# A change to a kernel

A Trainium2 kernel in raw Bass. Each change is traced through the code before it is run; then its result is given, and at the end why.

## The inputs

The reference program's inputs, by name, type and shape:

~~~text
x: float32 [4, 512, 256]
cond_1024: float32 [4, 256]
L0_cond_adaln_mamba_w: float32 [256, 768]
L0_cond_adaln_mamba_b: float32 [768]
L0_cond_adaln_mlp_w: float32 [256, 768]
L0_cond_adaln_mlp_b: float32 [768]
L0_cond_mlp_w1: float32 [256, 512]
L0_cond_mlp_w2: float32 [256, 512]
L0_cond_mlp_w3: float32 [512, 256]
L0_cond_fwd_in_w: float32 [256, 1024]
L0_cond_fwd_xproj_w: float32 [512, 640]
L0_cond_fwd_dt_bias: float32 [512]
L0_cond_fwd_A_log: float32 [512, 64]
L0_cond_fwd_D: float32 [512]
L0_cond_fwd_out_w: float32 [512, 256]
L0_cond_bwd_in_w: float32 [256, 1024]
L0_cond_bwd_xproj_w: float32 [512, 640]
L0_cond_bwd_dt_bias: float32 [512]
L0_cond_bwd_A_log: float32 [512, 64]
L0_cond_bwd_D: float32 [512]
L0_cond_bwd_out_w: float32 [512, 256]
L1_cond_mat_qkv_w: float32 [768, 256]
L1_cond_q_bias: float32 [256]
L1_cond_v_bias: float32 [256]
L1_cond_scale_mul: float32 [1, 16, 1, 1]
L1_cond_proj_w: float32 [256, 256]
L1_cond_proj_b: float32 [256]
L1_cond_ada_w: float32 [1536, 256]
L1_cond_ada_b: float32 [1536]
L1_cond_fc1_w: float32 [1024, 256]
L1_cond_fc1_b: float32 [1024]
L1_cond_fc2_w: float32 [256, 1024]
L1_cond_fc2_b: float32 [256]
~~~

## The kernel

This version passes the check below. Parts that the changes do not touch are left out, as marked.

~~~python
from contextlib import ExitStack
import concourse.bass as bass
from concourse import mybir
F32 = mybir.dt.float32
BF16 = mybir.dt.bfloat16
ALU = mybir.AluOpType
ACT = mybir.ActivationFunctionType
AX = mybir.AxisListType
P = 128
B = 4
L = 512
D = 256
DI = 512
NS = 64
HID = 512
FF = 1024
H = 16
HD = D // H
TT = L // P
KD = D // P
KI = DI // P
KH = HID // P
KF = FF // P
LANE = 32
HG = P // LANE
NG = H // HG
# ... lines 27 to 33 stand in the diff
PERIODS = UNITS // HG
S_PERIODS = (UNITS - LEAD) // S_STEP
Q_MAX_PERIOD = {HG * g - 2: g for g in range(1, NG)}
LANES_PERIOD = {HG * (g + 1) + 1: g for g in range(NG - 1)}
# ... lines 38 to 42 left out
HALF = ROWS // 2
SLOTS = 2
# ... lines 45 to 51 stand in the diff
DT_CAP = 30.0
IN_AT = (0, 1, 2, 4, 5, 6, 8, 9, 10, 12, 13, 14, 16, 17, 18, 20)
# ... lines 54 to 73 left out
EPS_MAMBA = 1e-5
EPS_LN = 1e-6
EPS_NORM = 1e-12
MAX_SCALE_MUL = 4.605170185988092
SHIFT, SCALE = 0, 1
GATE_MAMBA, GATE_MLP, GAMMA1, GAMMA2 = range(4)
Q_BIAS, V_BIAS, PROJ_B, FC2_B = range(4)
# ... lines 81 to 103 left out
def build(nc, inp, out):
    ctx = ExitStack()
    with ctx:
        def sb(name, shape, dtype=F32):
            return ctx.enter_context(nc.sbuf_tensor(name, shape, dtype))
        def sem(name):
            return ctx.enter_context(nc.semaphore(name))
        ident = sb("ident", [P, P])
# ... lines 112 to 114 left out
        mod = sb("mod", [P, 4, 2, KD, B])
        gate = sb("gate", [P, 4, D])
# ... lines 117 to 120 left out
        fc2_w = xproj_w[:].rearrange("p k n -> p (k n)")[:, 0:KF * D].rearrange("p (k d) -> p k d", d=D)
# ... lines 122 to 128 left out
        out_w = sb("out_w", [P, 2, KI, D])
        w3 = sb("w3", [P, KH, D])
        qkv_w = sb("qkv_w", [P, KD, 3 * D])
# ... lines 132 to 138 stand in the diff
        x_ahead = sb("x_ahead", [P, TT, D])
        stats = sb("stats", [P, TT, 6])
        mean_var = sb("mean_var", [P, TT, 2])
        var_eps = sb("var_eps", [P, TT])
        std = sb("std", [P, TT])
        rstd = sb("rstd", [P, TT])
        x_norm = sb("x_norm", [P, TT, D])
# ... lines 146 to 151 left out
        x_ssm, x_mlp = [part[:, 2 * i:2 * i + 2, :].rearrange("p r l -> p (r l)").rearrange("p (t d) -> p t d", d=D) for i in range(2)]
        x_att = x_ssm
# ... lines 154 to 165 left out
        y_chan = states[:, :, :].rearrange("p (a k) l -> p a k l", a=2)
# ... lines 167 to 172 left out
        gated = x_norm
        after_inflow = inflow_tok[:].rearrange("p a t c -> p (a t) c")
        qk = after_inflow[:, 0:TT, :]
        h_t = after_inflow[:, TT:TT + KD, :]
        qk_sq = state[:, :, :]
        v_ones = silu_z[:, 1, :, :].rearrange("p k (h e) -> p k h e", e=LANE)
        qk_pad = decay[:, :, :].rearrange("p r l -> p (r l)").rearrange("p (t g c) -> p t g c", t=TT, g=2 * NG)
        norm_sq = sb("norm_sq", [P, TT, 2 * H])
        norm = norm_sq
        norm_max = norm_sq
        norm_inv = sb("norm_inv", [P, TT, 2 * H])
        q_t = dt[:, 1, :, :]
        k_t = dtx_tok[:, 1, :, :]
        probs_t = [y_gated[:, i // KI, i % KI, :] for i in range(2 * KI)] + [states[:, KI + i, :] for i in range(KI)]
        o_lanes = c_rows[:].rearrange("p a j l -> p (a j) l")
# ... lines 188 to 194 stand in the diff
        banks = [ctx.enter_context(nc.psum_tensor(f"bank{i}", [P, 512], F32))[:] for i in range(8)]
        guest = banks[GUEST_BANK:GUEST_BANK + 2]
# ... lines 197 to 207 left out
        in_loaded = sem("in_loaded")
        out_stored = sem("out_stored")
# ... lines 210 to 215 stand in the diff
        a_exp_done = sem("a_exp_done")
        a_ready = sem("a_ready")
        cap_ready = sem("cap_ready")
        q_scale_ready = sem("q_scale_ready")
# ... lines 220 to 224 left out
        ln_stat = sem("ln_stat")
        ln_aggr = sem("ln_aggr")
        ln_var = sem("ln_var")
        ln_std = sem("ln_std")
        ln_rstd = sem("ln_rstd")
# ... lines 230 to 235 stand in the diff
        ahead_var = sem("ahead_var")
        ahead_power = sem("ahead_power")
# ... lines 238 to 265 left out
        y_ready = sem("y_ready")
        y_turned = sem("y_turned")
# ... lines 268 to 291 stand in the diff
        q_max_ready = sem("q_max_ready")
        scores_t_mm = sem("scores_t_mm")
# ... lines 294 to 307 left out
        home = dict(cond=cond[:], mod_w=mod_w, mod_b=mod_b[:], gate_w=gate_w, gate_b=gate_b, dt_b=dt_b[:], a_log=a_log[:],
                    d_skip=d_skip[:], out_w=out_w[:], w3=w3[:], qkv_w=qkv_w[:], row_b=row_b[:], scale_mul=scale_mul[:],
                    proj_w=proj_w[:], fc1_b=fc1_b[:])
        ROW_INPUTS = ("gate_b", "row_b", "scale_mul")
        def load(eng, name, signal):
            src = inp[name].partition_broadcast(P) if name in ROW_INPUTS else inp[name]
            if name == "scale_mul":
                src = inp[name][0, :].partition_broadcast(P)
            eng.dma_start(home[name], src).then_inc(signal, 16)
        RES = 4
        x_of = [x_in, x_ssm, x_mlp, x_att, x_out]
# ... lines 319 to 335 left out
        def _(sp):
# ... lines 337 to 375 left out
            def batch(b, last):
                for r in range(0, BATCH_ROWS, HALF):
# ... lines 378 to 390 left out
                    if at == 24 and (d == 0 or not last):
                        sp.wait_ge(in_mm, (b * 2 + d + 2) * 2 * KI)
                    if at in (24, 26):
                        if d == 0 and not last:
                            load_in(0, (at - 24) // HALF)
                        elif (d == 0) == last:
                            load_fc1((at - 24) // HALF)
                    if at == 54 and (d == 0 or not last):
                        sp.wait_ge(b_tok_mm, b * 2 + d + 2)
# ... lines 400 to 403 left out
                sp.wait_ge(mlp_mm, (b + 1) * 2 * KH)
                sp.dma_start(fc2_w, inp["fc2_w"]).then_inc(fc2_loaded, 16)
                if not last:
                    sp.wait_ge(lanes_turned, (b + 1) * NG)
# ... lines 408 to 417 stand in the diff
            sp.wait_ge(out_stored, 16 * (B + 1))
        @block.gpsimd
        def _(pool):
            pool.memset(ident[:], 0.0).then_inc(ident_zero, 1)
            pool.wait_ge(ident_zero, 1)
            pool.affine_select(out=ident[:], in_=ident[:], compare_op=ALU.not_equal, fill=1.0, base=0,
                               pattern=[[-1, P]], channel_multiplier=1).then_inc(ident_ready, 1)
            pool.wait_ge(ident_ready, 1)
            pool.wait_ge(ssm_loaded, 16 * len(SSM))
            for d in range(2):
# ... lines 428 to 433 stand in the diff
            def prepare(n, d, s):
                if s in DTX_AT:
                    k = DTX_AT.index(s)
                    pool.wait_ge(dt_ready, n * KI + k + 1)
                    pool.tensor_tensor(dtx[:, k, :], dt[:, d, k, :], xs[:, k, :], ALU.mult).then_inc(dtx_ready, 1)
            def look_ahead(b, s):
                if s == AHEAD_POWER_AT:
                    pool.wait_ge(ahead_var, b + 1)
                    pool.tensor_tensor(rstd[:], var_eps[:], minus_half[:].to_broadcast([P, TT]), ALU.pow).then_inc(ahead_power, 1)
# ... lines 443 to 454 left out
            def batch(b, last):
# ... lines 456 to 463 left out
                pool.memset(qk_pad[:], 0.0).then_inc(pads_zero, 1)
                pool.wait_ge(pads_zero, b + 1)
                key_lanes = qk_pad[:, :, NG:2 * NG, :].rearrange("p t g (h e) -> p t (g h) e", e=LANE)
# ... lines 467 to 473 stand in the diff
        @block.scalar
        def _(act):
            act.wait_ge(first_loaded, 16 * len(FIRST))
            act.activation(silu_cond[:], cond[:], ACT.Silu).then_inc(cond_ready, 1)
# ... lines 478 to 491 stand in the diff
            def prepare(n, d, s):
# ... lines 493 to 500 left out
                if s in DT_EXP_AT:
# ... lines 502 to 505 left out
                    act.activation(part[:, k, :], part[:, k, :], ACT.Exp).then_inc(dt_exp, 1)
# ... lines 507 to 519 left out
            def look_ahead(b, s):
                if s == AHEAD_SHIFT_AT[1]:
                    act.wait_ge(ahead_turned, (b + 1) * KD)
                    act.activation(h_ssm[:, 1, :], guest[0], ACT.Identity, bias=mod[:, 0, SHIFT, 1, b:b + 1],
                                   scale=mod[:, 0, SCALE, 1, b:b + 1]).then_inc(h_high_ready, 1)
            def feed_scan(b, r):
# ... lines 526 to 535 left out
                act.activation(b_diag[:, r % SLOTS, :], ident[:], ACT.Copy,
                               scale=b_tok[:, d, TT - 1, s:s + 1]).then_inc(inflow_tok_ready, 1)
                for k in range(KI):
                    act.wait_ge(scanned, (row - SLOTS) * KI + k + 1 + TILE_CREDIT)
                    act.activation(decay[:, r % SLOTS * KI + k, :], dt[:, d, k, :], ACT.Exp,
                                   scale=a_neg[:, d, k, s:s + 1]).then_inc(decay_ready, 1)
# ... lines 542 to 546 left out
            def batch(b, last):
# ... lines 548 to 556 left out
                for k in range(KI):
                    act.wait_ge(y_turned, b * 2 * KI + k + 1)
                    act.activation(y_chan[:, 0, k, :], banks[k], ACT.Copy).then_inc(y_chan_act, 1)
                for k in range(KI // 2):
                    act.wait_ge(y_turned, b * 2 * KI + KI + k + 1)
                    act.activation(y_chan[:, 1, k, :], banks[KI + k], ACT.Copy).then_inc(y_chan_act, 1)
                ln(b, 1)
                for m in range(KH):
# ... lines 565 to 576 stand in the diff
                act.wait_ge(q_max_turned, b * NG + 1)
                act.activation(q_t[:, 0, :], banks[7], ACT.Copy).then_inc(q_max_ready, 1)
                for v in range(UNITS):
                    g, at = v // STEPS, v % STEPS
                    act.wait_ge(scores_t_mm, b * UNITS + v + 1)
                    if v >= len(probs_t):
                        act.wait_ge(pv_mm, b * NG * TT + (v - len(probs_t)) // HG + 1)
                    act.activation(probs_t[v % len(probs_t)], banks[S_BANKS + v % T_BANKS], ACT.Exp,
                                   scale=-1.0).then_inc(probs_t_ready, 1)
# ... lines 586 to 589 left out
                act.activation(o_t[:, 1, :], banks[1], ACT.Copy).then_inc(o_t_ready, 1)
# ... lines 591 to 597 left out
        def _(pe):
# ... lines 599 to 612 left out
            for b in range(B):
                for g in range(4):
# ... lines 615 to 618 left out
                    for kc in range(KD):
                        last = pe.matmul(banks[1 + u % 4][:, 0:D], c[:, kc, b:b + 1].to_broadcast([P, P]),
# ... lines 621 to 623 left out
            pe.wait_ge(mod_ready, 2)
# ... lines 625 to 638 stand in the diff
                    m, kc = at // KD, at % KD
# ... lines 640 to 647 left out
                    elif kc == 0:
                        pe.wait_ge(in_ready, n * 2 * KI + m - 1)
                    if m < KI:
                        lhs, rhs = in_w[:, kc, m * P:(m + 1) * P], h_ssm[:, kc, :]
                    else:
                        lhs, rhs = h_ssm[:, kc, (m - KI) * P:(m - KI + 1) * P], in_w[:, kc, DI:2 * DI]
# ... lines 654 to 717 left out
            def turn_inflow(b, r, k):
# ... lines 719 to 723 left out
                to = banks[k % INFLOW_BANKS]
# ... lines 725 to 743 left out
            def scan_row(b, r, last):
                d, s = r // NS, r % NS
                for k in range(KI):
# ... lines 747 to 756 left out
                    elif back >= 0:
                        sum_up(b, back // KI, back % KI)
                    if k == 1:
                        if d == 0 or not last:
# ... lines 761 to 779 stand in the diff
                    sum_up(b, back // KI, back % KI)
                pe.wait_ge(dtx_tok_ready, (b * 2 + (2 if last else 3)) * KI)
                for d in range(2):
                    if d == 1:
                        pe.wait_ge(y_ready, (b * 2 + 2) * TT)
                    for k in range(KI):
                        for t in range(TT):
# ... lines 787 to 804 stand in the diff
                for m in range(KH):
                    for w in range(2):
                        for kc in range(KD):
                            last = pe.matmul(banks[m + w * KH], w12[:, w, kc, m * P:(m + 1) * P], h_t[:, kc, :],
# ... lines 809 to 831 stand in the diff
                        return
                    owner = x - S_BANKS
                    for k, p in enumerate(TURN_PERIODS):
                        if turn_slot(p) == owner:
                            if p in Q_MAX_PERIOD:
                                pe.wait_ge(q_max_ready, b * NG + Q_MAX_PERIOD[p] + 1)
                            else:
                                pe.wait_ge(o_ready, b * NG + LANES_PERIOD[p] + 1)
# ... lines 840 to 843 left out
                def scores(u):
                    t, g, i = u % STEPS // HG, u // STEPS, u % HG
                    if u >= LEAD:
# ... lines 847 to 852 stand in the diff
                def turn_q_max(g, to):
                    pe.wait_ge(neg_ready, b * UNITS + (g + 1) * STEPS)
                    for t in range(TT):
                        last = pe.transpose(to[:, t * P:(t + 1) * P], qk_pad[:, t, g, :], ident[:])
                    last.then_inc(q_max_turned, 1)
                def scores_t(v):
# ... lines 859 to 866 stand in the diff
                    pe.matmul(banks[S_BANKS + v % T_BANKS], k_t[a, g, kt * P:(kt + 1) * P], q_t[a, g, :], start=True,
                              stop=True).then_inc(scores_t_mm, 1)
                def weigh(j):
                    g, kt = j // TT, j % TT
                    pe.wait_ge(probs_t_ready, b * UNITS + (j + 1) * HG)
                    if g and kt == 0:
                        pe.wait_ge(lanes_ready, b * NG + g)
                    for v in range(j * HG, (j + 1) * HG):
                        i = t_head(v)
                        last = pe.matmul(banks[7][i * LANE:(i + 1) * LANE, :], v_ones[:, kt, g * HG + i, :],
                                         probs_t[v % len(probs_t)], start=(kt == 0),
                                         stop=(kt == TT - 1), tile_position=(0, i * LANE))
                    last.then_inc(pv_mm, 1)
                def turn_lanes(g, to):
                    pe.wait_ge(lanes_ready, b * NG + g + 1)
                    for t in range(TT):
                        last = pe.transpose(to[:, t * P:(t + 1) * P], o_lanes[:, g, t * P:(t + 1) * P], ident[:])
# ... lines 884 to 890 stand in the diff
                    if j < S_PERIODS:
# ... lines 892 to 911 left out
                turn_lanes(NG - 1, turn_bank(PERIODS))
                pe.wait_ge(o_ready, (b + 1) * NG)
                for t in range(TT):
                    for f in range(KD):
# ... lines 916 to 922 stand in the diff
                    for kc in range(KD):
                        last = pe.matmul(banks[m], fc1_w[:, kc, m * P:(m + 1) * P], h_t[:, kc, :],
                                         start=(kc == 0), stop=(kc == KD - 1))
# ... lines 926 to 932 stand in the diff
        def _(dve):
            dve.wait_ge(first_loaded, 16 * len(FIRST))
            dve.wait_ge(mod_mm, 1)
            dve.tensor_tensor(mod[:].rearrange("p i w f b -> p (i w f) b"),
                              banks[0][:, 0:16 * B].rearrange("p (g b) -> p g b", b=B),
                              mod_b[:].rearrange("p i w f -> p (i w f)").unsqueeze(2).to_broadcast([P, 16, B]),
                              ALU.add).then_inc(mod_sum, 1)
            dve.wait_ge(mod_sum, 1)
            one_plus = mod[:, :, SCALE, :, :].rearrange("p i f b -> p i (f b)")
            dve.tensor_scalar(one_plus, one_plus, 1.0, None, ALU.add).then_inc(mod_ready, 1)
            dve.wait_ge(mod_ready, 1)
            ssm_mod = mod[:, 0, :, :, :].rearrange("p w f b -> p (w f b)")
            dve.tensor_scalar(ssm_mod, ssm_mod, 0.5, None, ALU.mult).then_inc(mod_ready, 1)
            for b in range(B):
                for g in range(4):
                    u = b * 4 + g
                    dve.wait_ge(gate_mm, u + 1)
                    dve.tensor_tensor(gate_all[:, b, g, :], banks[1 + u % 4][:, 0:D], gate_b[:, g, :],
                                      ALU.add).then_inc(gate_ready, 1)
            dve.wait_ge(a_exp_done, 1)
            dve.tensor_scalar(a_neg[:], a_exp[:], -1.0, None, ALU.mult).then_inc(a_ready, 1)
            dve.wait_ge(rest_loaded, 16 * len(REST))
            dve.tensor_scalar(scale_cap[:], scale_mul[:], MAX_SCALE_MUL, None, ALU.min).then_inc(cap_ready, 1)
# ... lines 956 to 1007 stand in the diff
                    dve.wait_ge(tanh_ready, n * 2 * KI + m + 1)
                    to = xs[:, m, :] if m < KI else silu_z[:, d, m - KI, :]
                    dve.scalar_tensor_tensor(to, part[:, m % KI, :], 1.0, guest[m % 2], ALU.add, ALU.mult).then_inc(in_ready, 1)
# ... lines 1011 to 1013 left out
                if s in DT_CAP_AT:
                    k = DT_CAP_AT.index(s)
                    dve.wait_ge(dt_mm, n * KI + k + 1)
                    dve.tensor_scalar(part[:, k, :], guest[(k + 1) % 2], dt_b[:, d, k:k + 1], DT_CAP,
                                      ALU.add, ALU.min).then_inc(dt_capped, 1)
                if s in DT_READY_AT:
                    k = DT_READY_AT.index(s)
                    dve.wait_ge(dt_log, n * KI + k + 1)
                    dve.scalar_tensor_tensor(dt[:, d, k, :], guest[(k + 1) % 2], dt_b[:, d, k:k + 1], part[:, k, :],
                                             ALU.add, ALU.max).then_inc(dt_ready, 1)
# ... lines 1024 to 1065 left out
            def batch(b, last):
# ... lines 1067 to 1081 left out
                dve.wait_ge(x_loaded, (b + 1) * 16)
                dve.wait_ge(gate_loaded, (b + 1) * 16)
# ... lines 1084 to 1133 stand in the diff
                    lane = i * LANE + HD
                    dve.tensor_reduce(qk_pad[:, t, g, lane:lane + 1], score_bank(u), AX.X,
                                      ALU.min).then_inc(neg_ready, 1)
                def divide(g, at):
                    o = at.rearrange("p (t i e) -> p t i e", t=TT, e=LANE)
                    dve.wait_ge(lanes_turned, b * NG + g + 1)
                    dve.reciprocal(sum_inv[:, g % 2, :, :], o[:, :, :, HD]).then_inc(sum_inv_ready, 1)
                    dve.wait_ge(sum_inv_ready, b * NG + g + 1)
                    dve.tensor_tensor(o_rows[:, :, g * HG * HD:(g + 1) * HG * HD].rearrange("p t (i e) -> p t i e", e=HD),
                                      o[:, :, :, 0:HD], sum_inv[:, g % 2, :, :].unsqueeze(3).to_broadcast([P, TT, HG, HD]),
                                      ALU.mult).then_inc(o_ready, 1)
                for u in range(LEAD):
                    least(u)
                for j in range(PERIODS):
# ... lines 1148 to 1150 left out
                    if j in Q_MAX_PERIOD:
                        g = Q_MAX_PERIOD[j]
                        dve.wait_ge(q_max_turned, b * NG + g + 1)
                        dve.tensor_copy(q_t[:, g, :], turn_bank(j)).then_inc(q_max_ready, 1)
                    if j in LANES_PERIOD:
                        divide(LANES_PERIOD[j], turn_bank(j))
# ... lines 1157 to 1165 stand in the diff
    import numpy as np
    import concourse.bacc as bacc
# ... lines 1168 to 1215 left out
~~~

## The check

Each version is built for the chip and then run in the instruction-level simulator with its race detector on. The run must end, and the outputs must be finite and agree with the reference within bounds. A version can fail by a data race, a semaphore race, a deadlock, NaN or inf, wrong values, a read of memory that it has not written, or a refusal by the build. The simulator fills memory that was never written with NaN and refuses most reads of bytes that still belong to an earlier tile. The race detector takes semaphore waits and drains, with what follows from them, as order. Queue order serves between TensorE's matmuls and transposes, except in the row-tile case below; on another engine it does not order a compute instruction's write after an earlier compute instruction's read, whatever the distance. It also counts as data races, when nothing orders them, two engines on one PSUM bank and 32-partition quadrant, reads included; two matmuls from different row tiles of one tiling mode into one bank and quadrant; and two Pool instructions in which different Q7 cores both read or both write the same 16 partitions, the cores being counted from each operand's start partition. A wait on an engine's compute instruction covers its earlier compute instructions. Most reads of SBUF or PSUM bytes last written under another tensor's name are refused, padding included.

## Change 1, to the kernel above

~~~diff
--- before.py
+++ after.py
@@ -27,7 +27,7 @@
 STEPS = TT * NG
 UNITS = TT * H
 LEAD = 31
-LEAD_BANKS = 7
+LEAD_BANKS = 6
 S_BANKS = 3
 T_BANKS = HG
 S_STEP = 3
@@ -45,7 +45,11 @@
 BATCH_ROWS = 2 * NS
 TILE_CREDIT = SLOTS * KI
 WEIGH_CREDIT = HALF * PAIRS + 1
-RES_CREDIT = 4
+RES_BANK = 2
+LN_BANK = 6
+LN_ACT = KD * TT - 1
+TURN_BANK = 6
+LATE_TURN_AT = {1: 1, 4: 2, 7: 3}
 INFLOW_BANKS = 2
 GUEST_BANK = 2
 SUM_LAG = KI + 2
@@ -132,7 +136,7 @@
         row_b = sb("row_b", [P, 4, D])
         scale_mul = sb("scale_mul", [P, H])
         scale_cap = sb("scale_cap", [P, H])
-        q_scale = sb("q_scale", [P, H])
+        qk_scale = sb("qk_scale", [P, 2 * H])
         proj_w = sb("proj_w", [P, KD, D])
         fc1_b = sb("fc1_b", [P, KF])
         x_in = sb("x_in", [P, TT, D])
@@ -188,7 +192,6 @@
         sum_inv = sb("sum_inv", [P, 2, TT, HG])
         o_rows = state[:, 0:2, :].rearrange("p r l -> p (r l)").rearrange("p (t d) -> p t d", d=D)
         o_t = state[:, 2:2 + KD, :]
-        biased = dt[:, 1, 0:2, :].rearrange("p r l -> p (r l)").rearrange("p (t d) -> p t d", d=D)
         silu_a = state
         ab = after_inflow[:, 0:KH, :]
         gelu_h = y_gated[:, :, :, :].rearrange("p a k l -> p (a k) l")
@@ -210,6 +213,7 @@
         ident_zero = sem("ident_zero")
         ident_ready = sem("ident_ready")
         ones_ready = sem("ones_ready")
+        sign_ready = sem("sign_ready")
         pads_ready = sem("pads_ready")
         diag_ready = sem("diag_ready")
         cond_ready = sem("cond_ready")
@@ -230,6 +234,7 @@
         ln_norm = sem("ln_norm")
         ln_turned = sem("ln_turned")
         ln_ready = sem("ln_ready")
+        ln_low_ready = sem("ln_low_ready")
         half_ready = sem("half_ready")
         ahead_stat = sem("ahead_stat")
         ahead_aggr = sem("ahead_aggr")
@@ -268,24 +273,25 @@
         y_chan_act = sem("y_chan_act")
         y_chan_dve = sem("y_chan_dve")
         res_mm = sem("res_mm")
-        res_biased = sem("res_biased")
         res_gated = sem("res_gated")
         res_ready = sem("res_ready")
         mlp_mm = sem("mlp_mm")
         mlp_silu = sem("mlp_silu")
         mlp_ready = sem("mlp_ready")
         qkv_mm = sem("qkv_mm")
-        qk_ready = sem("qk_ready")
+        q_ready = sem("q_ready")
+        k_ready = sem("k_ready")
         v_ready = sem("v_ready")
         sq_ready = sem("sq_ready")
         norm_sq_ready = sem("norm_sq_ready")
         norm_ready = sem("norm_ready")
         norm_max_ready = sem("norm_max_ready")
         norm_inv_ready = sem("norm_inv_ready")
-        q_inv_ready = sem("q_inv_ready")
+        qk_inv_ready = sem("qk_inv_ready")
         qk_unit = sem("qk_unit")
         qk_turned = sem("qk_turned")
         qk_t_ready = sem("qk_t_ready")
+        q_t_first = sem("q_t_first")
         scores_mm = sem("scores_mm")
         neg_ready = sem("neg_ready")
         q_max_turned = sem("q_max_turned")
@@ -408,10 +414,10 @@
                     sp.wait_ge(fc1_mm, (b + 1) * KF)
                     for kc in range(KD):
                         load_in(1, kc)
-                    sp.wait_ge(res_mm, (b + 1) * RES * 2)
+                    sp.wait_ge(res_mm, (b + 1) * RES * TT)
                     for kc in range(KI):
                         load_xproj(1, kc)
-                sp.wait_ge(res_ready, (b * RES + RES) * 2)
+                sp.wait_ge(res_ready, (b + 1) * RES * TT)
                 sp.dma_start(out_rows[b], x_out[:]).then_inc(out_stored, 16)
             for b in range(B):
                 batch(b, b == B - 1)
@@ -428,6 +434,7 @@
                 for k in range(KI):
                     pool.tensor_scalar(d_diag[:, d, k, :], ident[:], d_skip[:, d, k:k + 1], None,
                                        ALU.mult).then_inc(diag_ready, 1)
+            pool.memset(qk_scale[:, H:2 * H], -1.0).then_inc(sign_ready, 1)
             pool.memset(minus_half[:], -0.5).then_inc(half_ready, 1)
             pool.wait_ge(half_ready, 1)
             pool.sem_inc(weighed, WEIGH_CREDIT)
@@ -467,7 +474,8 @@
                 pool.memset(key_lanes[:, :, :, HD:HD + 1], -1.0).then_inc(pads_ready, 1)
                 pool.memset(v_ones, 1.0).then_inc(ones_ready, 1)
                 for t in range(TT):
-                    pool.wait_ge(qk_ready, b * TT + t + 1)
+                    pool.wait_ge(q_ready, b * TT + t + 1)
+                    pool.wait_ge(k_ready, b * TT + t + 1)
                     pool.tensor_tensor(qk_sq[:, t, :], qk[:, t, :], qk[:, t, :], ALU.mult).then_inc(sq_ready, 1)
             for b in range(B):
                 batch(b, b == B - 1)
@@ -478,14 +486,20 @@
             act.wait_ge(ssm_loaded, 16 * len(SSM))
             act.activation(a_exp[:], a_log[:], ACT.Exp).then_inc(a_exp_done, 1)
             act.wait_ge(cap_ready, 1)
-            act.activation(q_scale[:], scale_cap[:], ACT.Exp).then_inc(q_scale_ready, 1)
+            act.activation(qk_scale[:, 0:H], scale_cap[:], ACT.Exp).then_inc(q_scale_ready, 1)
             def ln(b, i):
-                n = b * 3 + i - 1
-                act.wait_ge(ln_var, n + 1)
-                act.activation(std[:], var_eps[:], ACT.Sqrt).then_inc(ln_std, 1)
-                act.wait_ge(ln_turned, n + 1)
-                act.activation(h_t[:, 1, :], banks[1], ACT.Identity, bias=mod[:, i, SHIFT, 1, b:b + 1],
-                               scale=mod[:, i, SCALE, 1, b:b + 1]).then_inc(ln_ready, 1)
+                n = (b * 3 + i - 1) * TT
+                def shift(t):
+                    act.wait_ge(ln_turned, n + t + 1)
+                    for f in range(0 if t < TT - 1 else KD - 1, KD):
+                        act.activation(h_t[:, f, t * P:(t + 1) * P], banks[LN_BANK + f][:, t * P:(t + 1) * P], ACT.Identity,
+                                       bias=mod[:, i, SHIFT, f, b:b + 1], scale=mod[:, i, SCALE, f, b:b + 1]).then_inc(ln_ready, 1)
+                for t in range(TT):
+                    act.wait_ge(ln_var, n + t + 1)
+                    act.activation(std[:, t:t + 1], var_eps[:, t:t + 1], ACT.Sqrt).then_inc(ln_std, 1)
+                    if t:
+                        shift(t - 1)
+                shift(TT - 1)
             act.wait_ge(mod_ready, 2)
             act.wait_ge(gate_ready, 4 * B)
             act.wait_ge(a_ready, 1)
@@ -565,12 +579,20 @@
                     act.wait_ge(mlp_mm, (b * KH + m) * 2 + 1)
                     act.activation(silu_a[:, m, :], banks[m], ACT.Silu).then_inc(mlp_silu, 1)
                 ln(b, 2)
-                act.wait_ge(norm_sq_ready, (b + 1) * TT)
-                act.activation(norm[:], norm_sq[:], ACT.Sqrt).then_inc(norm_ready, 1)
-                for i in range(0, 2 * NG, 2):
+                def root(t):
+                    act.wait_ge(norm_sq_ready, b * TT + t + 1)
+                    act.activation(norm[:, t, :], norm_sq[:, t, :], ACT.Sqrt).then_inc(norm_ready, 1)
+                for t in range(TT):
+                    act.wait_ge(qkv_mm, b * TT + t + 1)
+                    act.activation(qk[:, t, D:2 * D], banks[t][:, D:2 * D], ACT.Copy).then_inc(k_ready, 1)
+                    if t:
+                        root(t - 1)
+                root(TT - 1)
+                for i in range(1, 2 * NG):
+                    g = i // 2
                     act.wait_ge(qk_turned, b * 2 * NG + i + 1)
-                    to = q_t[:, i, :] if i < NG else k_t[:, i - NG, :]
-                    act.activation(to, banks[i], ACT.Copy).then_inc(qk_t_ready, 1)
+                    to = k_t[:, g, :] if i % 2 else q_t[:, g, :]
+                    act.activation(to, banks[TURN_BANK + i % 2], ACT.Copy).then_inc(qk_t_ready, 1)
                 def lanes(g):
                     act.wait_ge(pv_mm, (b * NG + g + 1) * TT)
                     act.activation(o_lanes[:, g, :], banks[7], ACT.Copy).then_inc(lanes_ready, 1)
@@ -625,14 +647,20 @@
             pe.wait_ge(a_ready, 1)
             pe.wait_ge(ssm_loaded, 16 * len(SSM))
             pe.wait_ge(diag_ready, 2 * KI)
+            def ln_turn(b, i, t):
+                pe.wait_ge(ln_norm, (b * 3 + i - 1) * TT + t + 1)
+                for f in range(KD):
+                    last = pe.transpose(banks[LN_BANK + f][:, t * P:(t + 1) * P], x_norm[:, t, f * P:(f + 1) * P], ident[:])
+                last.then_inc(ln_turned, 1)
+            def ln_wait(b, i, t):
+                n = b * 3 + i - 1
+                pe.wait_ge(ln_ready, n * LN_ACT + min((t + 1) * KD, LN_ACT))
+                if t == TT - 1:
+                    pe.wait_ge(ln_low_ready, n + 1)
             def ln(b, i):
-                n = b * 3 + i - 1
-                for t in range(TT):
-                    pe.wait_ge(ln_norm, n * TT + t + 1)
-                    for f in range(KD):
-                        last = pe.transpose(banks[f][:, t * P:(t + 1) * P], x_norm[:, t, f * P:(f + 1) * P], ident[:])
-                last.then_inc(ln_turned, 1)
-                pe.wait_ge(ln_ready, (n + 1) * KD)
+                for t in range(TT):
+                    ln_turn(b, i, t)
+                ln_wait(b, i, TT - 1)
             def prepare(n, d, s, ahead=None, first=False):
                 if s in IN_AT:
                     at = IN_AT.index(s)
@@ -761,19 +789,19 @@
                             prepare(b * 2 + d + 1, 1 - d, s, b + 2 if d == 0 and not last else None)
                         if d == 0 and not last:
                             look_ahead(b + 1, s, b * 2 + 1)
-            def residual_rows(lhs, rhs, steps):
-                for t in range(TT):
-                    for c in range(steps):
-                        last = pe.matmul(banks[t // 2][:, (t % 2) * D:(t % 2 + 1) * D], lhs(c, t), rhs(c),
-                                         start=(c == 0), stop=(c == steps - 1))
-                    if t % 2:
-                        last.then_inc(res_mm, 1)
+            def residual_tile(t, lhs, rhs, steps, bias=None):
+                to = banks[RES_BANK + t // 2][:, (t % 2) * D:(t % 2 + 1) * D]
+                if bias is not None:
+                    pe.matmul(to, ident[0:1, 0:1].to_broadcast([1, P]), row_b[0:1, bias, :], start=True, stop=False)
+                for c in range(steps):
+                    last = pe.matmul(to, lhs(c, t), rhs(c), start=(c == 0 and bias is None), stop=(c == steps - 1))
+                last.then_inc(res_mm, 1)
             for at in range(NS):
                 look_ahead(0, at, None)
             for at in range(NS):
                 prepare(0, 0, at, first=True)
             def batch(b, last):
-                pe.wait_ge(res_biased, b * 4 + RES_CREDIT)
+                pe.wait_ge(res_gated, b * RES * TT)
                 for r in range(BATCH_ROWS):
                     scan_row(b, r, last)
                 for back in range(BATCH_ROWS * KI - SUM_LAG, BATCH_ROWS * KI):
@@ -787,18 +815,17 @@
                             last = pe.transpose(banks[d * KI + k][:, t * P:(t + 1) * P], y_tok[:, d, t, k * P:(k + 1) * P], ident[:])
                         last.then_inc(y_turned, 1)
                 pe.wait_ge(y_chan_act, b * 6 + KI)
-                for d in range(2):
+                for k in range(KI):
+                    for t in range(TT):
+                        pe.matmul(banks[t][:, 0:D], y_chan[:, 0, k, t * P:(t + 1) * P], out_w[:, 0, k, :],
+                                  start=(k == 0), stop=False)
+                pe.wait_ge(y_chan_act, b * 6 + KI + KI // 2)
+                pe.wait_ge(y_chan_dve, (b + 1) * (KI // 2))
+                for t in range(TT):
                     for k in range(KI):
-                        if d == 1:
-                            if k < KI // 2:
-                                pe.wait_ge(y_chan_act, b * 6 + KI + k + 1)
-                            else:
-                                pe.wait_ge(y_chan_dve, b * 2 + k - 1)
-                        for t in range(TT):
-                            last = pe.matmul(banks[t][:, 0:D], y_chan[:, d, k, t * P:(t + 1) * P], out_w[:, d, k, :],
-                                             start=(d == 0 and k == 0), stop=(d == 1 and k == KI - 1))
-                            if d == 1 and k == KI - 1 and t % 2:
-                                last.then_inc(res_mm, 1)
+                        last = pe.matmul(banks[t][:, 0:D], y_chan[:, 1, k, t * P:(t + 1) * P], out_w[:, 1, k, :],
+                                         start=False, stop=(k == KI - 1))
+                    last.then_inc(res_mm, 1)
                 ln(b, 1)
                 pe.wait_ge(rest_loaded, 16 * len(REST))
                 pe.wait_ge(w12_loaded, 32 * (b + 1))
@@ -809,23 +836,32 @@
                                              start=(kc == 0), stop=(kc == KD - 1))
                         last.then_inc(mlp_mm, 1)
                 pe.wait_ge(mlp_ready, (b + 1) * KH)
-                residual_rows(lambda c, t: ab[:, c, t * P:(t + 1) * P], lambda c: w3[:, c, :], KH)
-                ln(b, 2)
-                for t in range(TT):
+                for t in range(TT):
+                    if t == TT - 1:
+                        ln_turn(b, 2, 0)
+                    residual_tile(t, lambda c, t: ab[:, c, t * P:(t + 1) * P], lambda c: w3[:, c, :], KH)
+                for t in range(TT):
+                    if t + 1 < TT:
+                        ln_turn(b, 2, t + 1)
+                    ln_wait(b, 2, t)
                     for kc in range(KD):
                         pe.matmul(banks[t], h_t[:, kc, t * P:(t + 1) * P], qkv_w[:, kc, 0:2 * D],
                                   start=(kc == 0), stop=(kc == KD - 1))
                     for kc in range(KD):
-                        last = pe.matmul(banks[4 + t][:, 0:D], h_t[:, kc, t * P:(t + 1) * P], qkv_w[:, kc, 2 * D:3 * D],
-                                         start=(kc == 0), stop=(kc == KD - 1))
+                        last = pe.matmul(banks[4 + t // 2][:, (t % 2) * D:(t % 2 + 1) * D], h_t[:, kc, t * P:(t + 1) * P],
+                                         qkv_w[:, kc, 2 * D:3 * D], start=(kc == 0), stop=(kc == KD - 1))
                     last.then_inc(qkv_mm, 1)
+                def turn_heads(g):
+                    for i in range(2):
+                        if g:
+                            pe.wait_ge(qk_t_ready, b * (2 * NG - 1) + 2 * (g - 1) + i)
+                        for t in range(TT):
+                            pe.wait_ge(qk_unit, b * TT + t + 1)
+                            last = pe.transpose(banks[TURN_BANK + i][:, t * P:(t + 1) * P], qk_pad[:, t, i * NG + g, :], ident[:])
+                        last.then_inc(qk_turned, 1)
+                turn_heads(0)
                 pe.wait_ge(v_ready, (b + 1) * TT)
-                for i in range(2 * NG):
-                    for t in range(TT):
-                        pe.wait_ge(qk_unit, b * TT + t + 1)
-                        last = pe.transpose(banks[i][:, t * P:(t + 1) * P], qk_pad[:, t, i, :], ident[:])
-                    last.then_inc(qk_turned, 1)
-                pe.wait_ge(qk_t_ready, (b + 1) * 2 * NG)
+                pe.wait_ge(q_t_first, b + 1)
                 def slot_free(x):
                     if x < S_BANKS:
                         pe.wait_ge(neg_ready, b * UNITS + lead_last(x) + 1)
@@ -847,6 +883,8 @@
                         slot_free(score_slot(u))
                     elif u >= LEAD_BANKS:
                         pe.wait_ge(neg_ready, b * UNITS + u - LEAD_BANKS + 1)
+                    if u % STEPS == 0:
+                        pe.wait_ge(qk_t_ready, b * (2 * NG - 1) + 2 * g + 1)
                     a = slice(i * LANE, (i + 1) * LANE)
                     pe.matmul(score_bank(u), q_t[a, g, t * P:(t + 1) * P], k_t[a, g, :], start=True,
                               stop=True).then_inc(scores_mm, 1)
@@ -859,8 +897,10 @@
                     g, kt, i = v // STEPS, v % STEPS // HG, t_head(v)
                     if v % STEPS == 0:
                         pe.wait_ge(q_max_ready, b * NG + g + 1)
-                    if v < T_BANKS:
+                    if v < LEAD_BANKS - S_BANKS:
                         pe.wait_ge(neg_ready, b * UNITS + lead_last(S_BANKS + v) + 1)
+                    elif v < T_BANKS:
+                        pe.wait_ge(qk_t_ready, (b + 1) * (2 * NG - 1))
                     else:
                         pe.wait_ge(probs_t_ready, b * UNITS + v - T_BANKS + 1)
                     a = slice(i * LANE, (i + 1) * LANE)
@@ -884,7 +924,10 @@
                     last.then_inc(lanes_turned, 1)
                 for u in range(LEAD):
                     scores(u)
+                    if u in LATE_TURN_AT:
+                        turn_heads(LATE_TURN_AT[u])
                     if u == STEPS + LEAD_BANKS - 1:
+                        pe.wait_ge(qk_t_ready, (b + 1) * (2 * NG - 1))
                         turn_q_max(0, banks[7])
                 for j in range(PERIODS):
                     v, u = j * HG, LEAD + j * S_STEP
@@ -916,7 +959,8 @@
                         last = pe.transpose(banks[f][:, t * P:(t + 1) * P], o_rows[:, t, f * P:(f + 1) * P], ident[:])
                 last.then_inc(o_turned, 1)
                 pe.wait_ge(o_t_ready, (b + 1) * KD)
-                residual_rows(lambda c, t: o_t[:, c, t * P:(t + 1) * P], lambda c: proj_w[:, c, :], KD)
+                for t in range(TT):
+                    residual_tile(t, lambda c, t: o_t[:, c, t * P:(t + 1) * P], lambda c: proj_w[:, c, :], KD, PROJ_B)
                 ln(b, 3)
                 pe.wait_ge(fc1_loaded, 16 * KD * (b + 1))
                 for m in range(KF):
@@ -926,7 +970,8 @@
                     last.then_inc(fc1_mm, 1)
                 pe.wait_ge(fc1_ready, (b + 1) * KF)
                 pe.wait_ge(fc2_loaded, 16 * (b + 1))
-                residual_rows(lambda c, t: gelu_h[:, c, t * P:(t + 1) * P], lambda c: fc2_w[:, c, :], KF)
+                for t in range(TT):
+                    residual_tile(t, lambda c, t: gelu_h[:, c, t * P:(t + 1) * P], lambda c: fc2_w[:, c, :], KF, FC2_B)
             for b in range(B):
                 batch(b, b == B - 1)
         @block.vector
@@ -956,52 +1001,39 @@
             dve.wait_ge(gate_ready, 4 * B)
             dve.wait_ge(mod_ready, 2)
             dve.wait_ge(q_scale_ready, 1)
+            dve.wait_ge(sign_ready, 1)
             dve.sem_inc(scanned, TILE_CREDIT)
-            dve.sem_inc(res_biased, RES_CREDIT)
-            def ln(b, i, x, eps):
-                n = b * 3 + i - 1
-                dve.wait_ge(ln_stat, (n + 1) * TT)
-                for t in range(TT):
+            def residual(b, i, g, t):
+                n = (b * RES + i) * TT + t
+                dve.wait_ge(res_mm, n + 1)
+                src = banks[t][:, 0:D] if i == 0 else banks[RES_BANK + t // 2][:, (t % 2) * D:(t % 2 + 1) * D]
+                dve.tensor_tensor(gated[:, t, :], src, gate[:, g, :], ALU.mult).then_inc(res_gated, 1)
+                dve.wait_ge(res_gated, n + 1)
+                dve.tensor_tensor(x_of[i + 1][:, t, :], x_of[i][:, t, :], gated[:, t, :], ALU.add).then_inc(res_ready, 1)
+            def normalise(b, i, t):
+                n = (b * 3 + i) * TT + t
+                dve.wait_ge(ln_std, n + 1)
+                dve.reciprocal(rstd[:, t:t + 1], std[:, t:t + 1]).then_inc(ln_rstd, 1)
+                dve.wait_ge(ln_rstd, n + 1)
+                dve.tensor_scalar(x_norm[:, t, :], x_of[i + 1][:, t, :], mean_var[:, t, 0:1], rstd[:, t:t + 1],
+                                  ALU.subtract, ALU.mult).then_inc(ln_norm, 1)
+            def residual_ln(b, i, g, eps):
+                for t in range(TT):
+                    n = (b * 3 + i) * TT + t
+                    residual(b, i, g, t)
+                    dve.wait_ge(res_ready, (b * RES + i) * TT + t + 1)
+                    dve.bn_stats(stats[:, t, :], x_of[i + 1][:, t, :]).then_inc(ln_stat, 1)
+                    if t:
+                        normalise(b, i, t - 1)
+                    dve.wait_ge(ln_stat, n + 1)
                     dve.bn_aggr(mean_var[:, t, :], stats[:, t, :]).then_inc(ln_aggr, 1)
-                dve.wait_ge(ln_aggr, (n + 1) * TT)
-                dve.tensor_scalar(var_eps[:], mean_var[:, :, 1], eps, None, ALU.add).then_inc(ln_var, 1)
-                dve.wait_ge(ln_std, n + 1)
-                dve.reciprocal(rstd[:], std[:]).then_inc(ln_rstd, 1)
-                dve.wait_ge(ln_rstd, n + 1)
-                for t in range(TT):
-                    dve.tensor_scalar(x_norm[:, t, :], x[:, t, :], mean_var[:, t, 0:1], rstd[:, t:t + 1],
-                                      ALU.subtract, ALU.mult).then_inc(ln_norm, 1)
-                dve.wait_ge(ln_turned, n + 1)
-                dve.tensor_scalar(h_t[:, 0, :], banks[0], mod[:, i, SCALE, 0, b:b + 1], mod[:, i, SHIFT, 0, b:b + 1],
-                                  ALU.mult, ALU.add).then_inc(ln_ready, 1)
-            def add_up(b, i, n, tiles):
-                dve.wait_ge(res_gated, n + 1)
-                dve.tensor_tensor(x_of[i + 1][:, tiles, :], x_of[i][:, tiles, :], gated[:, tiles, :],
-                                  ALU.add).then_inc(res_ready, 1)
-                if i + 1 < RES:
-                    dve.wait_ge(res_ready, n + 1)
-                    for t in range(tiles.start, tiles.stop):
-                        dve.bn_stats(stats[:, t, :], x_of[i + 1][:, t, :]).then_inc(ln_stat, 1)
-            def residual(b, i, g, bias=None):
-                for p in range(2):
-                    n = (b * RES + i) * 2 + p
-                    tiles = slice(2 * p, 2 * p + 2)
-                    dve.wait_ge(res_mm, n + 1)
-                    if i == 0:
-                        for t in range(2 * p, 2 * p + 2):
-                            last = dve.tensor_tensor(gated[:, t, :], banks[t][:, 0:D], gate[:, g, :], ALU.mult)
-                        last.then_inc(res_gated, 1)
-                        add_up(b, i, n, tiles)
-                        continue
-                    src = banks[p].rearrange("p (t d) -> p t d", d=D)
-                    if bias is not None:
-                        dve.tensor_tensor(biased[:, tiles, :], src, row_b[:, bias:bias + 1, :].to_broadcast([P, 2, D]),
-                                          ALU.add).then_inc(res_biased, 1)
-                        dve.wait_ge(res_biased, b * 4 + (2 if i == 3 else 0) + p + 1 + RES_CREDIT)
-                        src = biased[:, tiles, :]
-                    dve.tensor_tensor(gated[:, tiles, :], src, gate[:, g, :].unsqueeze(1).to_broadcast([P, 2, D]),
-                                      ALU.mult).then_inc(res_gated, 1)
-                    add_up(b, i, n, tiles)
+                    dve.wait_ge(ln_aggr, n + 1)
+                    dve.tensor_scalar(var_eps[:, t:t + 1], mean_var[:, t, 1:2], eps, None, ALU.add).then_inc(ln_var, 1)
+                normalise(b, i, TT - 1)
+                dve.wait_ge(ln_turned, (b * 3 + i + 1) * TT)
+                dve.tensor_scalar(h_t[:, 0, (TT - 1) * P:TT * P], banks[LN_BANK][:, (TT - 1) * P:TT * P],
+                                  mod[:, i + 1, SCALE, 0, b:b + 1], mod[:, i + 1, SHIFT, 0, b:b + 1],
+                                  ALU.mult, ALU.add).then_inc(ln_low_ready, 1)
             def prepare(n, d, s):
                 if s in TANH_AT:
                     m = TANH_AT.index(s)
@@ -1084,50 +1116,47 @@
                 for k in range(KI // 2, KI):
                     dve.wait_ge(y_turned, b * 2 * KI + KI + k + 1)
                     dve.tensor_copy(y_chan[:, 1, k, :], banks[KI + k]).then_inc(y_chan_dve, 1)
-                residual(b, 0, GATE_MAMBA)
-                ln(b, 1, x_ssm, EPS_MAMBA)
+                residual_ln(b, 0, GATE_MAMBA, EPS_MAMBA)
                 dve.wait_ge(out_stored, 16 * (b + 1))
                 for m in range(KH):
                     dve.wait_ge(mlp_silu, b * KH + m + 1)
                     dve.wait_ge(mlp_mm, (b * KH + m + 1) * 2)
                     dve.tensor_tensor(ab[:, m, :], banks[4 + m], silu_a[:, m, :], ALU.mult).then_inc(mlp_ready, 1)
-                residual(b, 1, GATE_MLP)
-                ln(b, 2, x_mlp, EPS_LN)
+                residual_ln(b, 1, GATE_MLP, EPS_LN)
                 dve.wait_ge(ones_ready, b + 1)
                 def sum_squares(t):
                     dve.wait_ge(sq_ready, b * TT + t + 1)
                     dve.tensor_reduce(norm_sq[:, t, :], qk_sq[:, t, :].rearrange("p (h e) -> p h e", e=HD), AX.X,
                                       ALU.add).then_inc(norm_sq_ready, 1)
+                def unit(t):
+                    dve.wait_ge(norm_ready, b * TT + t + 1)
+                    dve.tensor_scalar(norm_max[:, t, :], norm[:, t, :], EPS_NORM, None, ALU.max).then_inc(norm_max_ready, 1)
+                    dve.wait_ge(norm_max_ready, b * TT + t + 1)
+                    dve.reciprocal(norm_inv[:, t, :], norm_max[:, t, :]).then_inc(norm_inv_ready, 1)
+                    dve.wait_ge(norm_inv_ready, b * TT + t + 1)
+                    dve.tensor_tensor(norm_inv[:, t, :], norm_inv[:, t, :], qk_scale[:], ALU.mult).then_inc(qk_inv_ready, 1)
+                    dve.wait_ge(qk_inv_ready, b * TT + t + 1)
+                    pad = qk_pad[:, t, :, :].rearrange("p g (h e) -> p (g h) e", e=LANE)
+                    dve.tensor_tensor(pad[:, :, 0:HD], qk[:, t, :].rearrange("p (h e) -> p h e", e=HD),
+                                      norm_inv[:, t, :].unsqueeze(2).to_broadcast([P, 2 * H, HD]),
+                                      ALU.mult).then_inc(qk_unit, 1)
+                dve.wait_ge(pads_ready, b + 1)
                 for t in range(TT):
                     dve.wait_ge(qkv_mm, b * TT + t + 1)
-                    dve.tensor_tensor(qk[:, t, 0:D], banks[t][:, 0:D], row_b[:, Q_BIAS, :], ALU.add)
-                    dve.tensor_copy(qk[:, t, D:2 * D], banks[t][:, D:2 * D]).then_inc(qk_ready, 1)
-                    dve.tensor_tensor(v_ones[:, t, :, 0:HD], banks[4 + t][:, 0:D].rearrange("p (h e) -> p h e", e=HD),
+                    dve.tensor_tensor(qk[:, t, 0:D], banks[t][:, 0:D], row_b[:, Q_BIAS, :], ALU.add).then_inc(q_ready, 1)
+                    dve.tensor_tensor(v_ones[:, t, :, 0:HD],
+                                      banks[4 + t // 2][:, (t % 2) * D:(t % 2 + 1) * D].rearrange("p (h e) -> p h e", e=HD),
                                       row_b[:, V_BIAS, :].rearrange("p (h e) -> p h e", e=HD),
                                       ALU.add).then_inc(v_ready, 1)
                     if t:
                         sum_squares(t - 1)
+                    if t > 1:
+                        unit(t - 2)
                 sum_squares(TT - 1)
-                dve.wait_ge(norm_ready, b + 1)
-                dve.tensor_scalar(norm_max[:], norm[:], EPS_NORM, None, ALU.max).then_inc(norm_max_ready, 1)
-                dve.wait_ge(norm_max_ready, b + 1)
-                dve.reciprocal(norm_inv[:], norm_max[:]).then_inc(norm_inv_ready, 1)
-                dve.wait_ge(norm_inv_ready, b + 1)
-                dve.tensor_tensor(norm_inv[:, :, 0:H], norm_inv[:, :, 0:H],
-                                  q_scale[:].unsqueeze(1).to_broadcast([P, TT, H]), ALU.mult).then_inc(q_inv_ready, 1)
-                dve.tensor_scalar(norm_inv[:, :, H:2 * H], norm_inv[:, :, H:2 * H], -1.0, None,
-                                  ALU.mult).then_inc(q_inv_ready, 1)
-                dve.wait_ge(q_inv_ready, (b + 1) * 2)
-                dve.wait_ge(pads_ready, b + 1)
-                for t in range(TT):
-                    pad = qk_pad[:, t, :, :].rearrange("p g (h e) -> p (g h) e", e=LANE)
-                    dve.tensor_tensor(pad[:, :, 0:HD], qk[:, t, :].rearrange("p (h e) -> p h e", e=HD),
-                                      norm_inv[:, t, :].unsqueeze(2).to_broadcast([P, 2 * H, HD]),
-                                      ALU.mult).then_inc(qk_unit, 1)
-                for i in range(1, 2 * NG, 2):
-                    dve.wait_ge(qk_turned, b * 2 * NG + i + 1)
-                    to = q_t[:, i, :] if i < NG else k_t[:, i - NG, :]
-                    dve.tensor_copy(to, banks[i]).then_inc(qk_t_ready, 1)
+                unit(TT - 2)
+                unit(TT - 1)
+                dve.wait_ge(qk_turned, b * 2 * NG + 1)
+                dve.tensor_copy(q_t[:, 0, :], banks[TURN_BANK]).then_inc(q_t_first, 1)
                 def least(u):
                     t, g, i = u % STEPS // HG, u // STEPS, u % HG
                     dve.wait_ge(scores_mm, b * UNITS + u + 1)
@@ -1157,9 +1186,9 @@
                 divide(NG - 1, turn_bank(PERIODS))
                 dve.wait_ge(o_turned, b + 1)
                 dve.tensor_copy(o_t[:, 0, :], banks[0]).then_inc(o_t_ready, 1)
-                residual(b, 2, GAMMA1, PROJ_B)
-                ln(b, 3, x_att, EPS_LN)
-                residual(b, 3, GAMMA2, FC2_B)
+                residual_ln(b, 2, GAMMA1, EPS_LN)
+                for t in range(TT):
+                    residual(b, 3, GAMMA2, t)
             for b in range(B):
                 batch(b, b == B - 1)
 def kernel(**inputs):
~~~

### Trace

1. Hunks in order.
- Constants: LEAD_BANKS 7→6, RES_BANK 2, LN_BANK 6, LN_ACT 7, TURN_BANK 6, LATE_TURN_AT.
- q_scale becomes qk_scale [P, 32]; `biased` is dropped.
- Semaphores are added or renamed: sign_ready, ln_low_ready, q_ready, k_ready, qk_inv_ready, q_t_first. res_biased goes.
- SP: res_mm and res_ready are counted per tile (4 per residual).
- Pool: memset of qk_scale's upper half; waits on q_ready and k_ready.
- ACT: `ln` works per tile on banks 6 and 7; K is copied from banks[t]; `root` per tile; seven head copies from banks 6 and 7.
- PE: ln_turn, ln_wait, residual_tile with a bias matmul, reordered out-projection, V in banks 4 and 5, turn_heads, new waits in scores and scores_t.
- DVE: residual_ln, normalise, unit, first q_t copy.

2. Constants and qk_scale. H = 16. ACT writes columns 0:16 (q_scale_ready), Pool columns 16:32 (sign_ready), and DVE waits for both before it reads. Every byte has a writer under that name. The memset -1.0 reproduces the removed `-1.0` multiply.

3. Residual counts. Each residual gives TT = 4 increments of res_mm, and `n = (b * RES + i) * TT + t` matches: b=0,i=0,t=0 waits for 1; b=3,i=3,t=3 waits for 64. SP waits (b+1)*16. `pe.wait_ge(res_gated, b * RES * TT)` is 0 for b=0 and 16 for b=1, so all gating reads of the earlier batch are finished. The removed res_biased wait is covered by it.

4. Out-projection. PE waits `y_chan_act, b * 6 + KI`, so ACT's reads of banks 0–3 are over before banks[t] are written. The d=1 waits cover banks 4–7 in full (ACT for 4 and 5, DVE for 6 and 7). Accumulation starts with start at k=0 and continues with start=False in the same bank; the four groups lie in four banks, so no bits are cleared by a neighbour. DVE then reads banks[0] while PE works in banks[1]: different banks, clean.

5. Per-tile ln, counting. ACT shift(0), shift(1), shift(2) give 2 increments each and shift(3) gives 1, total 7 = LN_ACT. ln_wait for t=0 asks n*7+2, for t=2 n*7+6, for t=3 n*7+7 plus ln_low_ready n+1. Columns 384:512 of h_t[:,0] come from DVE, the rest from ACT. Counts agree. On progress: DVE at t=1 normalises tile 0 after std(0), then issues var(1); ACT then makes std(1) and runs shift(0). No cycle appears.

6. Per-tile ln, banks. Can PE write bank 6 while ACT reads it? PE writes `banks[LN_BANK + f][:, t * P:(t + 1) * P]` after only `pe.wait_ge(ln_norm, (b * 3 + i - 1) * TT + t + 1)`. In batch 0, i=1, tile 1 this needs ln_norm ≥ 2. That comes from DVE normalise(1), which waits ln_std ≥ 2, which comes from ACT's std(1). ACT's order is std(0), std(1), shift(0), where shift(0) waits ln_turned ≥ 1 and reads banks 6 and 7, columns 0:128, all partitions. So ACT signals ln_std = 2 before shift(0). DVE normalise(1) and then PE's transposes of tile 1 into banks 6 and 7, columns 128:256, can follow with shift(0) still pending or running.

7. Does another wait put shift(0) before that transpose? DVE between them waits for res_mm ≥ 3, res_gated, res_ready, ln_stat, ln_aggr and ln_rstd, none signalled by ACT's shift. PE's `ln` calls ln_wait only after all four turns. In the reverse direction shift(0) waits only ln_turned ≥ 1, which is tile 0. The pair is unordered. The columns are disjoint, but the Trainium skill's PSUM page says a TensorE write and a ScalarE read in one bank and quadrant collide even at disjoint columns. The removed code waited for all tiles to be turned before either reader started. This suspicion stays open as a fault.

8. The last tile has a second pair. DVE reads banks[6] columns 384:512 after ln_turned ≥ 4. PE's fourth turn depends on std(3), and ACT runs shift(2), reading bank 6, after std(3). Nothing puts shift(2) before DVE's read. Two reads from two engines in one bank count as well.

9. residual_tile for i=1. Tile 0 goes to bank 2 columns 0:256 and increments res_mm at once; PE continues into bank 2 columns 256:512 for tile 1, while DVE, having met res_mm, reads bank 2. There is no wait between. The earlier code incremented only after odd t. Same class of fault. The data itself would be kept: tile 0's group is closed before tile 1's start clears the bits.

10. QKV. Both DVE (`banks[t][:, 0:D]`) and ACT (`banks[t][:, D:2 * D]`) wait only for qkv_mm t+1, so they read one bank unordered. The V tiles 0 and 1 share bank 4, so DVE's V read of tile 0 meets PE's write of tile 1: ln_wait for tile 1 does not depend on that V read.

11. Bias matmul: ident[0:1,0:1] is 1, broadcast to [1,128], with row_b[0:1, bias, :] as [1,256] moving operand; output [128,256] fits. Both start at partition 0. Start is set there, and the first c step has start false. Legal and numerically right.

12. Head turns. Seven qk_t_ready per batch in order k0,q1,k1,q2,k2,q3,k3. turn_heads(1) waits 0 and 1, with q_t_first covering bank 6; turn_heads(2) waits 2 and 3; turn_heads(3) waits 4 and 5. scores at u=16 wait 3: k1 is in. scores_t v=3 uses bank 6 after all 7, and v=0..2 use banks 3..5 with lead slots. turn_q_max at u=21 uses bank 7 after 7. These close, with no cycle.

13. Weighing. Counts, values and legality hold where printed. The first unordered bank access met is in ln(0,1), PE's tile 1 transpose against ACT's shift(0) in banks 6 and 7, and it needs no rare schedule to be unordered. Steps 8, 9 and 10 repeat the class. The forecast is a data race on a PSUM bank.

Verdict before the run: it fails with a data race (chance of passing: 4 in 100).

### Result

The version failed with a data race.

~~~text
PsumBankConflict: PSUM bank conflict (core 0): PE WRITE(bank6) and the earlier Activation READ(bank6) both use PSUM bank 6, partitions 0-31, and nothing orders them: the earlier instruction is Activation instruction #1101 and engine PE is only synchronized with Activation instructions through #1100.
Prior Instruction I-5294 : ACT Activation wait:S[ln_turned]>=1 out=[dt.float32@inflow_tok_set+2048:[[3072, 128], [1, 128]]] in=[dt.float32@bank6_set:[[512, 128], [1, 128]], dt.float32@mod_set+16:[[64, 128], [1, 1]], dt.float32@mod_set+24:[[64, 128], [1, 1]], 0] func=ActivationFunctionType.Identity  update:S[ln_ready]++1
Current Instruction I-17284 :  PE Matmult wait:S[ln_norm]>=2 out=[dt.float32@bank6_set+128:[[512, 128], [1, 128]]] in=[dt.float32@ident_set:[[128, 128], [1, 128]], dt.float32@x_norm_set+256:[[1024, 128], [1, 128]]] start_tensor_calc=True stop_tensor_calc=True is_transpose=True tile_size=(128, 128) tile_position=(0, 0) 
~~~

## Trying a fix

Step 6 found it: I-17284 is tile 1's transpose, waiting ln_norm>=2, and I-5294 is shift(0)'s bank 6 read, Activation #1101; PE knows only #1100. Each turn needs ln_ready for the previous tile, which also orders step 8. Steps 9 and 10 need separate banks or order.

~~~diff
--- before.py
+++ after.py
@@ -584,5 +584,5 @@
                     act.activation(norm[:, t, :], norm_sq[:, t, :], ACT.Sqrt).then_inc(norm_ready, 1)
                 for t in range(TT):
-                    act.wait_ge(qkv_mm, b * TT + t + 1)
+                    act.wait_ge(q_ready, b * TT + t + 1)
                     act.activation(qk[:, t, D:2 * D], banks[t][:, D:2 * D], ACT.Copy).then_inc(k_ready, 1)
                     if t:
@@ -650,4 +650,5 @@
             def ln_turn(b, i, t):
                 pe.wait_ge(ln_norm, (b * 3 + i - 1) * TT + t + 1)
+                pe.wait_ge(ln_ready, (b * 3 + i - 1) * LN_ACT + t * KD)
                 for f in range(KD):
                     last = pe.transpose(banks[LN_BANK + f][:, t * P:(t + 1) * P], x_norm[:, t, f * P:(f + 1) * P], ident[:])
@@ -791,5 +792,5 @@
                             look_ahead(b + 1, s, b * 2 + 1)
             def residual_tile(t, lhs, rhs, steps, bias=None):
-                to = banks[RES_BANK + t // 2][:, (t % 2) * D:(t % 2 + 1) * D]
+                to = banks[RES_BANK + t][:, 0:D]
                 if bias is not None:
                     pe.matmul(to, ident[0:1, 0:1].to_broadcast([1, P]), row_b[0:1, bias, :], start=True, stop=False)
@@ -849,5 +850,5 @@
                                   start=(kc == 0), stop=(kc == KD - 1))
                     for kc in range(KD):
-                        last = pe.matmul(banks[4 + t // 2][:, (t % 2) * D:(t % 2 + 1) * D], h_t[:, kc, t * P:(t + 1) * P],
+                        last = pe.matmul(banks[4 + t // 2 + t // 3][:, (t % 2) * D:(t % 2 + 1) * D], h_t[:, kc, t * P:(t + 1) * P],
                                          qkv_w[:, kc, 2 * D:3 * D], start=(kc == 0), stop=(kc == KD - 1))
                     last.then_inc(qkv_mm, 1)
@@ -1007,5 +1008,5 @@
                 n = (b * RES + i) * TT + t
                 dve.wait_ge(res_mm, n + 1)
-                src = banks[t][:, 0:D] if i == 0 else banks[RES_BANK + t // 2][:, (t % 2) * D:(t % 2 + 1) * D]
+                src = banks[t if i == 0 else RES_BANK + t][:, 0:D]
                 dve.tensor_tensor(gated[:, t, :], src, gate[:, g, :], ALU.mult).then_inc(res_gated, 1)
                 dve.wait_ge(res_gated, n + 1)
@@ -1146,5 +1147,5 @@
                     dve.tensor_tensor(qk[:, t, 0:D], banks[t][:, 0:D], row_b[:, Q_BIAS, :], ALU.add).then_inc(q_ready, 1)
                     dve.tensor_tensor(v_ones[:, t, :, 0:HD],
-                                      banks[4 + t // 2][:, (t % 2) * D:(t % 2 + 1) * D].rearrange("p (h e) -> p h e", e=HD),
+                                      banks[4 + t // 2 + t // 3][:, (t % 2) * D:(t % 2 + 1) * D].rearrange("p (h e) -> p h e", e=HD),
                                       row_b[:, V_BIAS, :].rearrange("p (h e) -> p h e", e=HD),
                                       ALU.add).then_inc(v_ready, 1)
~~~

Tile t's turn waits for 2t ACT reads, so the last turn also orders shift(2) before DVE's read. Residual tiles take banks 2 to 5; V tile 3 takes bank 6 once ln_wait has released it. ACT's K copy follows DVE's Q read through q_ready. V tiles 0 and 1 share bank 4 safely, since DVE has waited for the fourth turn. No cycle is visible; left-out bank users and the one-row bias matmul remain risks. Chance of passing: 77 in 100.

The patched version failed with a data race.

~~~text
PsumBankConflict: PSUM bank conflict (core 0): PE WRITE(bank6) and the earlier DVE READ(bank6) both use PSUM bank 6, partitions 0-31, and nothing orders them: the earlier instruction is DVE instruction #698 and engine PE is only synchronized with DVE instructions through #696. Two engines may not access one 2048-byte PSUM bank within the same 32-partition quadrant at the same time, reads included and whether or not their bytes overlap (here partitions 0-127 on DVE and 0-127 on PE): the bank is one single-ported RAM per partition and the hardware does not arbitrate. On trn2 the NEFF runs to completion and NRT reports TRAINIUM_NC_ERROR_TYPE_PSUM_COLLISION (NRT_EXEC_COMPLETED_WITH_ERR, code 1004), a colliding read can return corrupted data and a colliding Activation or DVE write is mostly dropped; measured for every pairing of a PE write, an Activation read or write and a DVE read or write in one block, clean across quadrants and across banks. Order the two with a semaphore wait, or put them on different banks. (neuron-cc's scheduler fences such pairs, in a pass concourse does not run; 
~~~

### A second try, on top of the first

The first fault is gone; the first patch fell short by bringing in a new pair. It put V tile 3 into bank 6, where `turn_heads(0)` writes next. That function waits for `qk_unit` inside its tile loop, so its first transpose needs only `unit(0)`. DVE runs `unit(0)` in the round of t=2; in the round of t=3 the Q addition and the V addition follow at once. Those are two instructions after the `qk_unit` increment, which fits PE's #696 and the V read's #698. The message is cut after its advice and names no instruction lines, so this match rests on the count. This repair puts the V reads before the first transpose. `pe.wait_ge(v_ready, (b + 1) * TT)` already stands just behind `turn_heads(0)`; it belongs in front.

~~~diff
--- before.py
+++ after.py
@@ -861,6 +861,6 @@
                             last = pe.transpose(banks[TURN_BANK + i][:, t * P:(t + 1) * P], qk_pad[:, t, i * NG + g, :], ident[:])
                         last.then_inc(qk_turned, 1)
+                pe.wait_ge(v_ready, (b + 1) * TT)
                 turn_heads(0)
-                pe.wait_ge(v_ready, (b + 1) * TT)
                 pe.wait_ge(q_t_first, b + 1)
                 def slot_free(x):
~~~

PE now knows all four V reads before it writes bank 6, and V needs nothing from the head turns, so no cycle arises. The counts stay as they were. Later, `qk_unit` at its fourth count covers the Q and K reads before the scores reuse banks 0 to 3, and `o_ready` covers the banks of the third residual. The unseen risk lies in left-out score slots and in the one-row bias matmul. Chance of passing: 80 in 100.

The patched version passed the check.

The pass bears out both patches as a whole; the separate residual banks, the V layout and K's wait for `q_ready` were tested by no run alone, and the patched version was not run on a chip. The patch cures the fault by real order and separate banks. It gives up some overlap: each later turn waits for ACT's reads of the tile before, and `turn_heads(0)` waits for every V read.

## Why change 1 failed

By the check's rule and the PSUM page, one bank and quadrant is enough for a conflict, at disjoint columns too. Before the change, `ln_turned` rose once after all tiles, and each bank then had one reader. The second fault came with the first patch: a bank's new tenant needs its read waited for by the next writer's first write, not by a later one. A run on a chip would be harmed whenever the accesses overlap in time: the PSUM page says hardware does not arbitrate, raises PSUM_COLLISION and mostly returns wrong data to the reader (not run).

The trace in hindsight. The forecast was right; steps 6 and 7 decided it. Step 10 is partly false: it says "DVE's V read of tile 0 meets PE's write of tile 1". DVE first finishes `residual_ln`, which waits for the fourth `ln_turned`; PE issues that turn after tile 1's V matmuls, so this pair is ordered. The unordered pair is tiles 2 and 3 in bank 5. The other faults, in steps 8, 9 and the Q/K reads of step 10, stand by the code, but no run reported them. The patched version orders or separates each of them. Step 12 leans on the left-out `score_bank`.

To carry over. When a whole-bank handover is split into per-tile handovers, check that each later tile's PSUM write is ordered after or before the reads of earlier tiles in the same bank and quadrant, even at disjoint columns, that reads by two engines there are ordered too, and trace which earlier instruction the writer's wait really covers.
